# Transformer layer: cross-attention, gated scan attention and mixture-of-experts feed-forward

A Trainium2 kernel in raw Bass, and a series of changes to it. Each change is traced through the code, then its result is given.

Five engine programs run side by side and are ordered only by counting semaphores, some of which a prologue `sem_inc` starts above zero. A loop over `B` = 4 batches projects a 4096-row context into keys (split into three parts in `kp`) and values (`vall`). The sync engine then copies these per head into `kslot` and `vslot` for a pipelined softmax attention. Each batch goes on to a second attention weighted by scanned decays, whose `mix` matmuls collect in PSUM bank 7. After the batches, eight routed experts and a shared one run through two weight buffers `wT[0]` and `wT[1]`: the tensor engine transposes weights into PSUM banks 0 and 1, the scalar engine copies them to `wT[k]`, and the vector engine adds the down products from banks 6 and 7 into `x_sb`.

## The inputs

The reference program's inputs, by name, type and shape:

~~~text
x: float32 [4, 256, 256]
ctx_1024: float32 [4, 4096, 256]
mask_BxS2_bf0: bool [4, 4096]
L0_xattn_Wq: float32 [256, 256]
L0_xattn_bq: float32 [256]
L0_xattn_Wkv: float32 [256, 512]
L0_xattn_bkv: float32 [512]
L0_xattn_Wout: float32 [256, 256]
L0_xattn_bout: float32 [256]
L0_attn_Wq: float32 [256, 256]
L0_attn_Wk: float32 [256, 256]
L0_attn_Wv: float32 [256, 256]
L0_attn_Wo: float32 [256, 256]
L0_attn_W_gamma: float32 [16]
L0_attn_b_gamma: float32 [16]
L0_attn_W_lambda: float32 [16]
L0_attn_b_lambda: float32 [16]
L0_ffn_gate_w: float32 [8, 256]
L0_ffn_wg: float32 [8, 128, 256]
L0_ffn_wu: float32 [8, 128, 256]
L0_ffn_wd: float32 [8, 256, 128]
L0_ffn_sg: float32 [128, 256]
L0_ffn_su: float32 [128, 256]
L0_ffn_sd: float32 [256, 128]
~~~

## The kernel

This version passes the check below. Parts that the changes do not touch are left out, as marked.

~~~python
from contextlib import ExitStack
import concourse.bass as bass
import concourse.mybir as mybir
from concourse.bass import ds
F32 = mybir.dt.float32
BF16 = mybir.dt.bfloat16
U8 = mybir.dt.uint8
ALU = mybir.AluOpType
ACT = mybir.ActivationFunctionType
AX = mybir.AxisListType
P = 128
B, T, D = 4, 256, 256
S = 4096
H, HD = 16, 16
NC = D // P
NQ = T // P
NT = B * NQ
CH = 512
NCH = S // CH
KT = S // P
ROWS = 6 * HD
UNITS = 8
TASKS = 16
HPB = 4
LEAD = 22
SCALE = HD ** -0.5
LN_EPS = 1e-5
NORM_EPS2 = 1e-24
E, F = 8, 128
WEIGHTS_LOADED = 16 * 16
KEY_STATS = 10
K_PARTS = (0, 0, 0, 1, 1, 2)
Q_PARTS = (2, 1, 0, 1, 0, 0)
LOADS = 12 * 16
def build(nc, x, ctx_, mask, Wq, bq, Wkv, bkv, Wout, bout, Aq, Ak, Av, Ao, W_g, b_g, W_l, b_l,
          gate_w, wg, wu, wd, sg, su, sd, out):
    with ExitStack() as top:
        sems = {}
        def sem(name):
            if name not in sems:
                sems[name] = top.enter_context(nc.semaphore(name))
            return sems[name]
        def sb(name, shape, dt=F32, scope=top):
            return scope.enter_context(nc.sbuf_tensor(name, shape, dt))
        ps = top.enter_context(nc.psum_tensor("ps", [P, 8, 512], F32))
        rho_dram = nc.dram_tensor("rho_scratch", [H, T], F32)
# ... lines 47 to 134 left out
        NCK = 2 * NCH
        @block.sync
        def _(sp):
# ... lines 138 to 153 left out
            with sp.Fori(0, B) as b:
                for c in range(NCH):
                    sp.wait_ge(sem("ctx_transposed"), b * NCH + (c + 1))
                    sp.dma_start(ctx_raw[c % 2][:, :, :], ctx_v[:, ds(b * NCH + c, 1), :, :].rearrange(
                        "p o t d -> p (o t) d")).then_inc(sem(f"ctx_loaded{c % 2}"), 16)
                sp.wait_ge(sem("k_low"), b * NCK + NCK)
                sp.wait_ge(sem("mask_ready"), 1)
                for s in range(4):
                    sp.dma_start(kslot[s][96:97, :].rearrange("o (c k) -> o c k", k=P),
                                 mrow[:, ds(b, 1), :].rearrange("c o k -> c (o k)")).then_inc(sem(f"k_loaded{s}"), 16)
                def load_keys(h):
                    slot, g, p0 = h % 4, h // 8, HD * (h % 8)
                    if h >= 4:
                        sp.wait_ge(sem("s2_done"), b * (H * UNITS) + (h - 3) * UNITS)
                    done = sem(f"k_loaded{slot}")
                    kd, qd = kslot[slot], qslot[slot]
                    for r, part in enumerate(K_PARTS):
                        sp.dma_start(kd[r * HD:(r + 1) * HD, :], kp[p0:p0 + HD, g, part, :]).then_inc(done, 16)
                    for r, part in enumerate(Q_PARTS):
                        sp.dma_start(qd[r * HD:(r + 1) * HD, :], qp[p0:p0 + HD, g, part, ds(b * T, T)]).then_inc(done, 16)
                def load_values(h):
                    if h < 2:
                        sp.wait_ge(sem("v_evacuated"), b * NCK + NCK)
                    else:
                        sp.wait_ge(sem("pv_done"), b * (H * UNITS) + (h - 1) * UNITS + 2)
                    sp.dma_start(vslot[h % 2][:, :, :], vall[:, h, :, :]).then_inc(sem(f"v_loaded{h % 2}"), 16)
                for h in range(4):
                    load_keys(h)
# ... lines 182 to 197 left out
            def load_expert(i, buf, g3, u3, d3):
                sp.wait_ge(sem("w_transposed"), i + 1)
                done = sem(f"w_loaded{buf}")
                sp.dma_start(wraw[buf][:, 0, :], g3).then_inc(done, 16)
                sp.dma_start(wraw[buf][:, 1, :], u3).then_inc(done, 16)
                sp.dma_start(wraw[buf][:, 2, :].rearrange("p (c f) -> p c f", c=NC),
                             d3.rearrange("(c p) f -> p c f", p=P)).then_inc(done, 16)
# ... lines 205 to 217 left out
        def _(pool):
            pool.sem_inc(sem("mt_parts"), 8)
            pool.memset(ident[:, :], 0.0).then_inc(sem("pool_const"), 1)
            pool.memset(identb[:, :], 0.0).then_inc(sem("pool_const"), 1)
# ... lines 222 to 236 left out
            def inverse_root(name, dst, src, need, w):
                pool.wait_ge(sem(name + "_var"), need)
                pool.tensor_tensor(dst, src, mhalf[:, 0:w], ALU.pow).then_inc(sem(name + "_root"), 1)
            inverse_root("ln1", rstd[:, :], veps[:, :], 1, NT)
            with pool.Fori(0, B) as b:
                def split_max(Hn, par):
                    pool.wait_ge(sem("nm_ready"), Hn + 3)
                    pool.wait_ge(sem("mt_transposed"), Hn + 1)
                    pool.sem_inc(sem("pool_past"), 1)
                    part = sem("mt_parts")
                    pool.tensor_copy(mt[:, par, :, 1], nm[:, par, :]).then_inc(part, 1)
                    pool.wait_ge(part, Hn * 4 + 9)
                    pool.tensor_tensor(nmr[:, :], nm[:, par, :], mt[:, par, :, 1], ALU.subtract).then_inc(part, 1)
                    pool.wait_ge(part, Hn * 4 + 10)
                    pool.sem_inc(sem("pool_past"), 1)
                    pool.tensor_copy(mt[:, par, :, 2], nmr[:, :]).then_inc(part, 1)
                    pool.wait_ge(part, Hn * 4 + 11)
# ... lines 254 to 259 left out
                pool.wait_ge(sem("scan_done"), b * 4 + 4)
                pool.sem_inc(sem("pool_past"), 1)
                pool.memset(vall[:, :, :, HD], 1.0).then_inc(sem("slot_ones"), 1)
            inverse_root("ln3", rstd[:, :], veps[:, :], 1, NT)
            pool.wait_ge(sem("x2_ready"), B)
            pool.memset(lower[:, :, :], 1.0).then_inc(sem("lower0"), 1)
            pool.wait_ge(sem("lower0"), 1)
            pool.affine_select(out=lower[:, :, :], in_=lower[:, :, :], compare_op=ALU.is_gt, fill=0.0, base=0,
                               pattern=[[1, E], [-1, E]], channel_multiplier=0).then_inc(sem("lower_ready"), 1)
        @block.tensor
        def _(pe):
            def transpose(dst, src, idt, **k):
                return pe.matmul(dst, src, idt, start=True, stop=True, is_transpose=True, **k)
            def transpose_all(name, src):
                for c in range(NC):
                    for half in range(2):
                        for i in range(4):
                            t = half * 4 + i
                            pe.wait_ge(sem(name + "_normed"), t + 1)
                            m = transpose(ps[:, 2 * c + half, i * P:(i + 1) * P], src[:, t, c * P:(c + 1) * P], ident[:, :])
                        m.then_inc(sem(name + "_turned"), 1)
            pe.sem_inc(sem("ctx_transposed"), 2)
            pe.sem_inc(sem("pv_done"), 2)
            pe.sem_inc(sem("accT_done"), 1)
            pe.sem_inc(sem("mt_transposed"), 2)
            pe.sem_inc(sem("w_transposed"), 2)
            pe.wait_ge(sem("ident_ready"), 4)
            transpose_all("ln1", sxn)
            pe.wait_ge(sem("weights_loaded"), WEIGHTS_LOADED)
            for i in range(4):
                for dc in range(NC):
                    for ec in range(NC):
                        m = transpose(ps[:, 4 + i, dc * D + ec * P:dc * D + (ec + 1) * P],
                                      araw[:, i, ec, dc * P:(dc + 1) * P], ident[:, :])
                m.then_inc(sem("a_turned"), 1)
            pe.wait_ge(sem("ln1T_ready"), 4)
            pe.wait_ge(sem("a_ready"), 4)
            for g in range(2):
                for half in range(2):
                    i = 2 * g + half
                    for c in range(NC):
                        m = pe.matmul(ps[:, 4 + i, :], wq_sb[:, c, g * P:(g + 1) * P],
                                      sxnT[:, c, half * 512:(half + 1) * 512], start=c == 0, stop=c == NC - 1)
                    m.then_inc(sem("q_proj"), 1)
            pe.wait_ge(sem("q_low"), 4)
            pe.wait_ge(sem("acc_zero"), 1)
            with pe.Fori(0, B) as b:
                def turn(c):
                    pe.wait_ge(sem(f"ctx_loaded{c % 2}"), b * (8 * NCH) + 16 * (c // 2 + 1))
                    if c:
                        pe.wait_ge(sem("ctxT_ready"), b * NCH + c)
                    for dc in range(NC):
                        for t in range(4):
                            m = transpose(ps[:, dc, t * P:(t + 1) * P], ctx_raw[c % 2][:, t, dc * P:(dc + 1) * P], ident[:, :])
                    m.then_inc(sem("ctx_transposed"), 1)
                def project(c):
                    pe.wait_ge(sem("ctxT_ready"), b * NCH + (c + 1))
                    for g in range(2):
                        if c:
                            pe.wait_ge(sem("k_rest"), b * NCK + (2 * c - 1 + g))
                        for dc in range(NC):
                            m = pe.matmul(ps[:, 2 + g, :], wkv_sb[:, dc, g * P:(g + 1) * P], ctxT[c % 2][:, dc, :],
                                          start=dc == 0, stop=dc == NC - 1)
                        m.then_inc(sem("k_proj"), 1)
                    for pair in range(2):
                        if c:
                            pe.wait_ge(sem("v_evacuated"), b * NCK + (2 * c - 1 + pair))
                        for j in range(2):
                            t = 2 * pair + j
# ... lines 329 to 333 left out
                for c in range(NCH):
                    if c + 1 < NCH:
                        turn(c + 1)
                    project(c)
                pe.wait_ge(sem("v_evacuated"), b * NCK + NCK)
                pe.wait_ge(sem("k_rest"), b * NCK + NCK)
                pe.wait_ge(sem("slot_ones"), b + 9)
                def max_task(H0, i, hh0):
                    hh, k = divmod(i, TASKS)
                    kc, qt = divmod(k, NQ)
                    slot = hh % 4
                    if k == 0:
                        pe.wait_ge(sem(f"k_loaded{slot}"), b * (4 * LOADS + 16) + hh0 * (LOADS // 4) + (16 + LOADS * (hh // 4 + 1)))
                    pe.wait_ge(sem("max_read"), H0 * TASKS + (i + 1))
                    pe.matmul(ps[:, 4 + i % 2, :], qslot[slot][0:ROWS + 1, qt * P:(qt + 1) * P],
                              kslot[slot][0:ROWS + 1, kc * 512:(kc + 1) * 512], start=True, stop=True
                              ).then_inc(sem("s1_done"), 1)
                def turn_max(H0, hh):
                    pe.wait_ge(sem("mt_parts"), H0 * 4 + (4 * hh + 12))
                    pe.wait_ge(sem("o_reduced"), H0 + (hh + 1))
                    bank = ps[96:100, 6 + hh % 2, 0:P].bitcast(BF16)
                    for qt in range(NQ):
                        m = transpose(bank[:, qt * P:(qt + 1) * P], mt[:, hh % 2, qt, :], identb[:, :], tile_position=(0, 96))
                    m.then_inc(sem("mt_transposed"), 1)
                def steps(H0, hh0, lo, hi, first=False, last=False):
                    for s in range(lo, hi):
                        hh, u = divmod(s, UNITS)
                        slot = hh % 4
                        live = not (last and s >= HPB * UNITS)
                        if live:
                            if u == 0:
# ... lines 365 to 370 left out
                            m.then_inc(sem("s2_done"), 1)
                        tasks = [i for i in (LEAD + 2 * s, LEAD + 2 * s + 1) if not (last and i >= HPB * TASKS)]
                        if tasks:
                            max_task(H0, tasks[0], hh0)
                        if not (first and s == 0) and s <= (HPB * UNITS if last else hi):
                            weigh(H0, hh0, s - 1)
                        if tasks:
                            max_task(H0, tasks[1], hh0)
                        if u == 2 and not (first and hh == 0):
                            pe.wait_ge(sem("acc_copied"), H0 + hh)
                            for qt in range(NQ):
                                m = transpose(ps[:, 6 + (hh - 1) % 2, T + qt * P:T + (qt + 1) * P], accS[:, qt * P:(qt + 1) * P], ident[:, :])
                            m.then_inc(sem("accT_done"), 1)
                        if u == 6 and live and not (last and hh == HPB - 1):
                            turn_max(H0, hh + 1)
                def weigh(H0, hh0, s):
                    hh, u = divmod(s, UNITS)
                    pe.wait_ge(sem("exp_done"), H0 * UNITS + (s + 3))
                    if u == 0:
                        pe.wait_ge(sem("o_reduced"), H0 + (hh + 1))
                        pe.wait_ge(sem(f"v_loaded{hh % 2}"), b * (H * 8) + hh0 * 8 + 16 * (hh // 2 + 1))
                    for j in range(4):
                        m = pe.matmul(ps[32 * j:32 * j + HD + 1, 6 + hh % 2, 0:T], vslot[hh % 2][:, 4 * u + j, :],
                                      pT[s % 2][:, j, :], start=u == 0, stop=u == UNITS - 1, tile_position=(0, 32 * j))
                    m.then_inc(sem("pv_done"), 1)
# ... lines 396 to 451 left out
                def mix(m):
# ... lines 453 to 455 left out
                    for j in range(2):
# ... lines 457 to 462 left out
                        mm = pe.matmul(ps[:, 7, c1], w[:, h, T:T + P], kk[:, 1, col], start=False, stop=True)
                    mm.then_inc(sem("mixed"), 1)
                affinity(0)
                affinity(1)
# ... lines 467 to 475 left out
                pe.wait_ge(sem("oT_ready"), b * 2 + 2)
                for qt in range(NQ):
                    for c in range(NC):
                        m = pe.matmul(ps[:, 1, qt * D:(qt + 1) * D], yT[:, c, qt * P:(qt + 1) * P], aoT[:, c, :],
                                      start=c == 0, stop=c == NC - 1)
                m.then_inc(sem("y_proj"), 1)
                pe.wait_ge(sem("x2_ready"), b + 1)
            transpose_all("ln3", xn3)
            pe.wait_ge(sem("gate_loaded"), 16)
            for c in range(NC):
                m = transpose(ps[:, 4, c * E:(c + 1) * E], g_raw[:, c * P:(c + 1) * P], ident[0:E, 0:E])
            m.then_inc(sem("gate_turned"), 1)
            pe.wait_ge(sem("gate_ready"), 1)
            pe.wait_ge(sem("ln3T_ready"), 4)
            for t in range(NT):
                for c in range(NC):
                    m = pe.matmul(ps[:, 5, t * E:(t + 1) * E], xn3T[:, c, t * P:(t + 1) * P], gT[:, c, :],
                                  start=c == 0, stop=c == NC - 1)
            m.then_inc(sem("logits"), 1)
            pe.wait_ge(sem("logits_read"), 1)
            def expert(e, k, nth):
                pe.wait_ge(sem(f"w_loaded{k}"), nth)
                if not (isinstance(e, int) and e == 0):
                    pe.wait_ge(sem("wT_ready"), e * 2)
                for i in range(2):
                    for c in range(NC):
                        transpose(ps[:, 0, (2 * i + c) * P:(2 * i + c + 1) * P], wraw[k][:, i, c * P:(c + 1) * P], ident[:, :])
                for c in range(NC):
                    m = transpose(ps[:, 1, c * P:(c + 1) * P], wraw[k][:, 2, c * P:(c + 1) * P], ident[:, :])
                m.then_inc(sem("w_transposed"), 1)
                pe.wait_ge(sem("wT_ready"), e * 2 + 2)
                for half in range(2):
                    pe.wait_ge(sem("h_ready"), e * 2 + (half + 1))
                    for i in range(2):
                        for c in range(NC):
                            m = pe.matmul(ps[:, 2 + 2 * half + i, :], wT[k][:, i, c * P:(c + 1) * P],
                                          xn3T[:, c, half * 512:(half + 1) * 512], start=c == 0, stop=c == NC - 1)
                    m.then_inc(sem("gu_done"), 1)
                for t in range(NT):
                    pe.wait_ge(sem("h_ready"), e * 2 + (t // 4 + 3))
                    pe.wait_ge(sem("down_read"), e * NT + (t + 1))
                    pe.matmul(ps[:, 6 + t % 2, 0:D], hT[k][:, t * P:(t + 1) * P], wT[k][:, 2, :],
                              start=True, stop=True).then_inc(sem("down_done"), 1)
            with pe.Fori(0, E // 2) as e2:
                for k in range(2):
                    expert(e2 * 2 + k, k, e2 * 48 + 48)
            expert(E, 0, 48 * (E // 2 + 1))
        @block.scalar
        def _(act):
            def copy(dst, src):
                return act.activation(dst, src, ACT.Copy)
            act.sem_inc(sem("exp_done"), 2)
            for i in range(4):
                act.wait_ge(sem("ln1_turned"), i + 1)
                copy(sxnT[:, i // 2, (i % 2) * 512:(i % 2 + 1) * 512], ps[:, i, :]).then_inc(sem("ln1T_ready"), 1)
            for i, dst in enumerate((aqT, akT, avT, aoT)):
                act.wait_ge(sem("a_turned"), i + 1)
                if i % 2 == 0:
                    act.wait_ge(sem("a_zero"), 2)
                    for dc in range(NC):
                        m = copy(dst[:, dc, :, 0:HD], ps[:, 4 + i, dc * D:(dc + 1) * D].rearrange("p (h e) -> p h e", e=HD))
                else:
                    m = copy(dst[:, :, :], ps[:, 4 + i, :].rearrange("p (c e) -> p c e", c=NC))
                m.then_inc(sem("a_ready"), 1)
            for i in range(4):
                g, half = divmod(i, 2)
                cols = slice(half * 512, (half + 1) * 512)
                act.wait_ge(sem("q_proj"), i + 1)
                act.activation(qp[:, g, 0, cols], ps[:, 4 + i, :], ACT.Identity, bias=bq_col[:, g:g + 1]).then_inc(sem("q_high"), 1)
                act.wait_ge(sem("q_rest"), i + 1)
                copy(qp[:, g, 1, cols], r1[i % 2][:, :]).then_inc(sem("q_mid"), 1)
            act.wait_ge(sem("a_ready"), 4)
            with act.Fori(0, B) as b:
                def evacuate(c):
                    act.wait_ge(sem("ctx_transposed"), b * NCH + (c + 3))
                    if c >= 2:
                        act.wait_ge(sem("v_proj"), b * NCK + 2 * (c - 1))
                    copy(ctxT[c % 2][:, :, :], ps[:, 0:2, :]).then_inc(sem("ctxT_ready"), 1)
                for s in range(4):
                    act.wait_ge(sem(f"k_loaded{s}"), b * (4 * LOADS + 16))
                evacuate(0)
                for c in range(NCH):
                    cols = slice(c * CH, (c + 1) * CH)
                    if c + 1 < NCH:
                        evacuate(c + 1)
                    for g in range(2):
                        act.wait_ge(sem("k_proj"), b * NCK + (2 * c + g + 1))
                        act.activation(kp[:, g, 0, cols], ps[:, 2 + g, :], ACT.Identity, bias=bk_col[:, g:g + 1]).then_inc(sem("k_high"), 1)
                    for g in range(2):
                        act.wait_ge(sem("k_rest"), b * NCK + (2 * c + g + 1))
                        copy(kp[:, g, 1, cols], r1[g][:, :]).then_inc(sem("k_mid"), 1)
                def qrow(H0, hh):
                    act.wait_ge(sem("mt_transposed"), H0 + (hh + 3))
                    copy(qslot[hh % 4][96:100, :], ps[96:100, 6 + hh % 2, 0:P].bitcast(BF16)).then_inc(sem("qrow_ready"), 1)
                def steps(H0, lo, hi, first=False, last=False):
                    for s in range(lo, hi):
                        hh, u = divmod(s, UNITS)
                        live = not (last and s >= HPB * UNITS)
                        if live:
                            act.wait_ge(sem("s2_done"), H0 * UNITS + (s + 1))
                            act.wait_ge(sem("pv_done"), H0 * UNITS + (s + 1))
                            act.activation(pT[s % 2][:, :, :], ps[:, 2 * (s % 2):2 * (s % 2) + 2, :].rearrange(
                                "p a (j t) -> p (a j) t", j=2), ACT.Exp, scale=SCALE).then_inc(sem("exp_done"), 1)
                        if u == 0 and not (first and hh == 0):
                            act.wait_ge(sem("pv_done"), H0 * UNITS + (s + 2))
                            act.wait_ge(sem("accT_done"), H0 + hh)
                            copy(accS[:, :], ps[:, 6 + (hh - 1) % 2, 0:T]).then_inc(sem("acc_copied"), 1)
                        if u == 6 and live and not (last and hh == HPB - 1):
                            qrow(H0, hh + 1)
                Hb = b * H
                qrow(Hb, 0)
                steps(Hb, 0, 4, first=True)
                with act.Fori(0, H // HPB - 1) as g:
                    steps(Hb + g * HPB, 4, 36)
                steps(Hb + (H - HPB), 4, 36, last=True)
                act.wait_ge(sem("on_turned"), b + 1)
                copy(oT[:, :, :], ps[:, 0, :].rearrange("p (c t) -> p c t", c=NC)).then_inc(sem("oT_ready"), 1)
                act.wait_ge(sem("xn_turned"), b + 1)
                copy(xnT[:, :, :], ps[:, 2, :].rearrange("p (c t) -> p c t", c=NC)).then_inc(sem("xnT_ready"), 1)
                act.wait_ge(sem("rk_proj"), b + 1)
                copy(k_sb[:, :, :], ps[:, 3, :].rearrange("p (q e) -> p q e", q=NQ)).then_inc(sem("rk_ready"), 1)
                for hg in range(4):
                    act.wait_ge(sem("qv_proj"), b * 4 + (hg + 1))
                    copy(qv[:, hg, :, :], ps[:, 4 + hg, :].rearrange("p (i t) -> p i t", i=2)).then_inc(sem("qv_ready"), 1)
                act.wait_ge(sem("gates"), b * 2 + 2)
                act.activation(sm["eg"][:, :], sm["ug"][:, :], ACT.Exp, scale=-1.0).then_inc(sem("gate_exp"), 1)
                act.activation(sm["el"][:, :], sm["ul"][:, :], ACT.Exp).then_inc(sem("gate_exp"), 1)
                act.wait_ge(sem("rho_turned"), b + 1)
                copy(rhoT[:, :], ps[0:NQ * H, 0, 0:P]).then_inc(sem("rhoT_ready"), 1)
                act.wait_ge(sem("mixed"), b * 8 + 8)
                copy(y_sb[:, :, :], ps[:, 7, :].rearrange("p (q e) -> p q e", q=NQ)).then_inc(sem("y_ready"), 1)
                act.wait_ge(sem("y_turned"), b + 1)
                copy(yT[:, :, :], ps[:, 0, :].rearrange("p (c t) -> p c t", c=NC)).then_inc(sem("oT_ready"), 1)
            for i in range(4):
                act.wait_ge(sem("ln3_turned"), i + 1)
                copy(xn3T[:, i // 2, (i % 2) * 512:(i % 2 + 1) * 512], ps[:, i, :]).then_inc(sem("ln3T_ready"), 1)
            act.wait_ge(sem("gate_turned"), 1)
            copy(gT[:, :, :], ps[:, 4, 0:NC * E].rearrange("p (c e) -> p c e", c=NC)).then_inc(sem("gate_ready"), 1)
            act.wait_ge(sem("lg_shifted"), 1)
            act.activation(pr[:, :, :], lg[:, :, :], ACT.Exp).then_inc(sem("lg_exp"), 1)
            def expert(e, k):
                act.wait_ge(sem("w_transposed"), e + 3)
                act.wait_ge(sem("down_done"), e * NT)
                copy(wT[k][:, 0:2, :], ps[:, 0, :].rearrange("p (i f) -> p i f", i=2)).then_inc(sem("wT_ready"), 1)
                copy(wT[k][:, 2, :], ps[:, 1, 0:D]).then_inc(sem("wT_ready"), 1)
                for half in range(2):
                    act.wait_ge(sem("gu_done"), e * 2 + (half + 1))
                    act.wait_ge(sem("h_ready"), e * 2 + (half + 1))
                    act.activation(silu[half][:, :], ps[:, 2 + 2 * half, :], ACT.Silu).then_inc(sem("silu_done"), 1)
            with act.Fori(0, E // 2) as e2:
                for k in range(2):
                    expert(e2 * 2 + k, k)
            expert(E, 0)
        @block.vector
        def _(dve):
            def normalise(name, n, src, dst, base, lane):
                for t in range(n):
                    dve.bn_stats(stats[:, t, :], src[:, t, :]).then_inc(sem(name + "_stats"), 1)
                dve.wait_ge(sem(name + "_stats"), base * n + n)
                dve.sem_inc(sem("dve_past"), 1)
                for t in range(n):
                    dve.bn_aggr(mv[:, t, :], stats[:, t, :]).then_inc(sem(name + "_aggr"), 1)
                dve.wait_ge(sem(name + "_aggr"), base * n + n)
                dve.tensor_scalar(veps[:, 0:n], mv[:, 0:n, 1], LN_EPS, None, ALU.add).then_inc(sem(name + "_var"), 1)
                refine(name, rstd[:, 0:n], veps[:, 0:n], newt[:, 0:n], base)
# ... lines 641 to 643 left out
            def refine(name, y, v, tmp, base):
                step = sem(name + "_newton")
                dve.wait_ge(sem(name + "_root"), base + 1)
                dve.tensor_tensor(tmp, y, y, ALU.mult).then_inc(step, 1)
                dve.wait_ge(step, base * 4 + 1)
                dve.tensor_tensor(tmp, tmp, v, ALU.mult).then_inc(step, 1)
                dve.wait_ge(step, base * 4 + 2)
                dve.tensor_scalar(tmp, tmp, -0.5, 1.5, ALU.mult, ALU.add).then_inc(step, 1)
                dve.wait_ge(step, base * 4 + 3)
                dve.tensor_tensor(y, y, tmp, ALU.mult).then_inc(step, 1)
                dve.wait_ge(step, base * 4 + 4)
            dve.sem_inc(sem("max_read"), 2)
            dve.sem_inc(sem("nm_ready"), 2)
            dve.sem_inc(sem("o_reduced"), 2)
            dve.sem_inc(sem("h_ready"), 2)
            dve.sem_inc(sem("down_read"), 2)
            for w in (aqT, avT):
                dve.memset(w[:, :, :, :], 0.0).then_inc(sem("a_zero"), 1)
            dve.wait_ge(sem("x_loaded"), 16)
            normalise("ln1", NT, x_sb, sxn, 0, 0)
            dve.wait_ge(sem("weights_loaded"), WEIGHTS_LOADED)
            dve.wait_ge(sem("ln1_normed"), NT)
            dve.tensor_tensor(x_sb[:, :, :], x_sb[:, :, :], bout_bc[:, :].unsqueeze(1).broadcast_to([P, NT, D]),
                              ALU.add).then_inc(sem("xb_ready"), 1)
            dve.tensor_scalar(mrow[:, :, :], mask_u8[:, :, :], -3e38, 10.0, ALU.mult, ALU.mult).then_inc(sem("mask_ready"), 1)
            for i in range(4):
                g, half = divmod(i, 2)
                cols = slice(half * 512, (half + 1) * 512)
                dve.wait_ge(sem("q_high"), i + 1)
                dve.scalar_tensor_tensor(out=r1[i % 2][:, :], in0=ps[:, 4 + i, :], scalar=bq_col[:, g:g + 1],
                                         in1=qp[:, g, 0, cols], op0=ALU.add, op1=ALU.subtract).then_inc(sem("q_rest"), 1)
                dve.wait_ge(sem("q_mid"), i + 1)
                dve.wait_ge(sem("q_rest"), i + 1)
                dve.tensor_tensor(qp[:, g, 2, cols], r1[i % 2][:, :], qp[:, g, 1, cols], ALU.subtract).then_inc(sem("q_low"), 1)
            dve.wait_ge(sem("q_rest"), 4)
            dve.wait_ge(sem("q_low"), 4)
            dve.memset(ps[:, 6:8, :], 0.0).then_inc(sem("acc_zero"), 1)
            with dve.Fori(0, B) as b:
                for s in range(2):
                    dve.wait_ge(sem(f"v_loaded{s}"), b * (H * 8))
                dve.wait_ge(sem("slot_ones"), b + 9)
                def values(c, pair):
                    dve.wait_ge(sem("v_proj"), b * NCK + (2 * c + pair + 1))
                    kt = 4 * c + 2 * pair
                    dve.tensor_tensor(vall[:, :, kt:kt + 2, 0:HD].rearrange("p h k e -> p k h e"),
                                      ps[:, 4 + pair, :].rearrange("p (k h e) -> p k h e", k=2, h=H),
                                      bv_bc[:, :].rearrange("p (h e) -> p h e", h=H).unsqueeze(1).broadcast_to([P, 2, H, HD]),
                                      ALU.add).then_inc(sem("v_evacuated"), 1)
                for c in range(NCH):
                    cols = slice(c * CH, (c + 1) * CH)
                    for g in range(2):
                        dve.wait_ge(sem("k_high"), b * NCK + (2 * c + g + 1))
                        dve.wait_ge(sem("k_low"), b * NCK + (2 * c - 1 + g if c else 0))
                        dve.scalar_tensor_tensor(out=r1[g][:, :], in0=ps[:, 2 + g, :], scalar=bk_col[:, g:g + 1],
                                                 in1=kp[:, g, 0, cols], op0=ALU.add, op1=ALU.subtract).then_inc(sem("k_rest"), 1)
                    values(c, 0)
                    for g in range(2):
                        dve.wait_ge(sem("k_mid"), b * NCK + (2 * c + g + 1))
                        dve.wait_ge(sem("k_rest"), b * NCK + (2 * c + g + 1))
                        dve.tensor_tensor(kp[:, g, 2, cols], r1[g][:, :], kp[:, g, 1, cols], ALU.subtract).then_inc(sem("k_low"), 1)
                    values(c, 1)
                def max_task(H0, i):
                    hh, k = divmod(i, TASKS)
                    kc, qt = divmod(k, NQ)
                    par = hh % 2
                    if k == 0:
                        dve.wait_ge(sem("nm_ready"), H0 + (hh + 1))
                    dve.wait_ge(sem("s1_done"), H0 * TASKS + (i + 1))
                    dve.tensor_reduce(pm[:, par, qt, kc:kc + 1], ps[:, 4 + i % 2, :], AX.X, ALU.max).then_inc(sem("max_read"), 1)
                    if k == TASKS - 1:
                        dve.wait_ge(sem("max_read"), H0 * TASKS + (i + 3))
                        dve.wait_ge(sem("mt_parts"), H0 * 4 + (hh * 4 + 4))
                        dve.tensor_reduce(nm[:, par, :], pm[:, par, :, :], AX.X, ALU.max, negate=True).then_inc(sem("nm_ready"), 1)
                def steps(H0, g0, lo, hi, first=False, last=False):
                    for s in range(lo, hi):
                        hh, u = divmod(s, UNITS)
                        for i in (LEAD + 2 * s, LEAD + 2 * s + 1):
                            if not (last and i >= HPB * TASKS):
                                max_task(H0, i)
                        if u == 3 and not (first and hh == 0):
                            dve.wait_ge(sem("accT_done"), H0 + (hh + 1))
                            dst = o_un[:, ds(g0 * (NQ * (HD + 1)) + (hh - 1) * NQ * (HD + 1), NQ * (HD + 1))]
                            dve.tensor_reduce(dst.rearrange("p (q c) -> p q c", q=NQ),
                                              ps[:, 6 + (hh - 1) % 2, T:2 * T].rearrange("p (q j c) -> p q c j", q=NQ, j=4)[:, :, 0:HD + 1, :],
                                              AX.X, ALU.add).then_inc(sem("o_reduced"), 1)
# ... lines 729 to 748 left out
                def chain(ins):
                    n[0] += 1
                    ins.then_inc(st, 1)
                    dve.wait_ge(st, b * KEY_STATS + n[0])
# ... lines 753 to 777 left out
                def scan(hg):
                    dve.wait_ge(sem(f"rows_loaded{hg}"), b * 32 + 32)
                    if hg >= 2:
                        dve.wait_ge(sem("mixed"), b * 8 + 2 * (hg - 1))
                    r = rows[:, 4 * hg:4 * hg + 4, :]
                    dve.memset(r[:, :, 0:T + 1:T], 0.0).then_inc(sem("rows_cut"), 1)
                    dve.wait_ge(sem("rows_cut"), b * 4 + (hg + 1))
                    flat = lambda t: t.rearrange("p h t -> p (h t)")
                    dve.tensor_tensor_scan(flat(dec[hg % 2][:, :, :]), flat(r), flat(starts[:, :, :]), 0.0,
                                           ALU.mult, ALU.add).then_inc(sem("scan_done"), 1)
                def weight(m):
                    hg, bank = m // 2, 1 + 2 * (m % 3)
                    dve.wait_ge(sem("affinity"), b * 16 + 2 * (m + 1))
                    dve.wait_ge(sem("scan_done"), b * 4 + (hg + 1))
                    w = dec[hg % 2][:, 2 * (m % 2):2 * (m % 2) + 2, :]
                    dve.tensor_tensor(w, w, ps[:, bank:bank + 2, 0:T + P], ALU.mult).then_inc(sem("weighted"), 1)
# ... lines 794 to 803 left out
            def chain(ins):
                n[0] += 1
                ins.then_inc(st, 1)
                dve.wait_ge(st, n[0])
# ... lines 808 to 814 left out
            chain(dve.tensor_reduce(sum8[:, :], pr[:, :, :], AX.X, ALU.add))
            chain(dve.reciprocal(sum8[:, :], sum8[:, :]))
            chain(dve.tensor_tensor(pr[:, :, :], pr[:, :, :], over_e(sum8), ALU.mult))
            other = lambda t: pr[:, t, :].unsqueeze(1).broadcast_to([P, E, E])
            own = lambda t: pr[:, t, :].unsqueeze(2).broadcast_to([P, E, E])
            dve.wait_ge(sem("lower_ready"), 1)
            for t in range(NT):
                dve.tensor_tensor(ahead[:, t, :, :], other(t), own(t), ALU.is_gt).then_inc(sem("ahead"), 1)
                dve.tensor_tensor(tie[:, t, :, :], other(t), own(t), ALU.is_equal).then_inc(sem("ahead"), 1)
            dve.wait_ge(sem("ahead"), 2 * NT)
            flat2 = lambda t: t[:, :, :, :].rearrange("p t e f -> p t (e f)")
            chain(dve.tensor_tensor(flat2(tie), flat2(tie), lower[:, :, :].rearrange("p e f -> p (e f)").unsqueeze(1).broadcast_to([P, NT, E * E]), ALU.mult))
            chain(dve.tensor_tensor(flat2(ahead), flat2(ahead), flat2(tie), ALU.add))
            chain(dve.tensor_reduce(rank[:, :, :], ahead[:, :, :, :], AX.X, ALU.add))
            chain(dve.scalar_tensor_tensor(out=cw[:, :, :].rearrange("p e t -> p t e"), in0=rank[:, :, :], scalar=1.5,
                                           in1=pr[:, :, :], op0=ALU.is_lt, op1=ALU.mult))
            def expert(e, k, shared=False):
                if not shared:
                    dve.wait_ge(sem("down_read"), e * NT + 2)
                    dve.tensor_copy(cwe[k][:, :], cw[:, ds(e, 1), :].rearrange("p o t -> p (o t)")).then_inc(sem("cwe_ready"), 1)
                for half in range(2):
                    dve.wait_ge(sem("silu_done"), e * 2 + (half + 1))
                    dve.wait_ge(sem("down_done"), e * NT)
                    dve.tensor_tensor(hT[k][:, half * 512:(half + 1) * 512], silu[half][:, :], ps[:, 3 + 2 * half, :],
                                      ALU.mult).then_inc(sem("h_ready"), 1)
                for t in range(NT):
                    dve.wait_ge(sem("down_done"), e * NT + (t + 1))
                    if not shared:
                        if t == 0:
                            dve.wait_ge(sem("cwe_ready"), e + 1)
                        dve.scalar_tensor_tensor(out=x_sb[:, t, :], in0=ps[:, 6 + t % 2, 0:D], scalar=cwe[k][:, t:t + 1],
                                                 in1=x_sb[:, t, :], op0=ALU.mult, op1=ALU.add).then_inc(sem("down_read"), 1)
                    else:
                        dve.tensor_tensor(x_sb[:, t, :], x_sb[:, t, :], ps[:, 6 + t % 2, 0:D], ALU.add).then_inc(sem("down_read"), 1)
            with dve.Fori(0, E // 2) as e2:
                for k in range(2):
                    expert(e2 * 2 + k, k)
            expert(E, 0, shared=True)
_INS = ['x', 'ctx_1024', 'mask_BxS2_bf0', 'L0_xattn_Wq', 'L0_xattn_bq', 'L0_xattn_Wkv', 'L0_xattn_bkv', 'L0_xattn_Wout',
        'L0_xattn_bout', 'L0_attn_Wq', 'L0_attn_Wk', 'L0_attn_Wv', 'L0_attn_Wo', 'L0_attn_W_gamma', 'L0_attn_b_gamma',
        'L0_attn_W_lambda', 'L0_attn_b_lambda', 'L0_ffn_gate_w', 'L0_ffn_wg', 'L0_ffn_wu', 'L0_ffn_wd', 'L0_ffn_sg',
        'L0_ffn_su', 'L0_ffn_sd']
def kernel(**inputs):
    import numpy as np
    import concourse.bacc as bacc
    from concourse.bass_utils import run_bass_kernel_spmd
    nc = bacc.Bacc("TRN2", target_bir_lowering=False, num_devices=1)
    arrays, args = {}, []
    for name in _INS:
        a = np.ascontiguousarray(inputs[name])
        arrays[f"in_{name}_dram"] = a
        args.append(nc.dram_tensor(f"in_{name}_dram", a.shape, mybir.dt.from_np(a.dtype), kind="ExternalInput").ap())
    o = nc.dram_tensor("out_0_dram", (B, T, D), F32, kind="ExternalOutput").ap()
# ... lines 868 to 871 left out
~~~

## The check

Each version is built for the chip and then run in the instruction-level simulator with its race detector on. The run must end, and the outputs must be finite and agree with the reference within bounds. A version can fail by a data race (a PSUM bank conflict among them), a semaphore race, a deadlock, NaN or inf, wrong values, a read of memory that it has not written, or a refusal by the build. The simulator fills memory that was never written with NaN and refuses most reads of bytes that still belong to an earlier tile.

## Change 1, to the kernel above

~~~diff
--- before.py
+++ after.py
@@ -283,6 +283,7 @@
             pe.sem_inc(sem("accT_done"), 1)
             pe.sem_inc(sem("mt_transposed"), 2)
             pe.sem_inc(sem("w_transposed"), 2)
+            pe.sem_inc(sem("down_done"), NT)
             pe.wait_ge(sem("ident_ready"), 4)
             transpose_all("ln1", sxn)
             pe.wait_ge(sem("weights_loaded"), WEIGHTS_LOADED)
@@ -495,15 +496,14 @@
             pe.wait_ge(sem("logits_read"), 1)
             def expert(e, k, nth):
                 pe.wait_ge(sem(f"w_loaded{k}"), nth)
-                if not (isinstance(e, int) and e == 0):
-                    pe.wait_ge(sem("wT_ready"), e * 2)
+                pe.wait_ge(sem("wT_ready"), e * 2 + 2)
                 for i in range(2):
                     for c in range(NC):
                         transpose(ps[:, 0, (2 * i + c) * P:(2 * i + c + 1) * P], wraw[k][:, i, c * P:(c + 1) * P], ident[:, :])
                 for c in range(NC):
                     m = transpose(ps[:, 1, c * P:(c + 1) * P], wraw[k][:, 2, c * P:(c + 1) * P], ident[:, :])
                 m.then_inc(sem("w_transposed"), 1)
-                pe.wait_ge(sem("wT_ready"), e * 2 + 2)
+                pe.wait_ge(sem("wT_ready"), e * 2 + 4)
                 for half in range(2):
                     pe.wait_ge(sem("h_ready"), e * 2 + (half + 1))
                     for i in range(2):
@@ -525,6 +525,7 @@
             def copy(dst, src):
                 return act.activation(dst, src, ACT.Copy)
             act.sem_inc(sem("exp_done"), 2)
+            act.sem_inc(sem("wT_ready"), 2)
             for i in range(4):
                 act.wait_ge(sem("ln1_turned"), i + 1)
                 copy(sxnT[:, i // 2, (i % 2) * 512:(i % 2 + 1) * 512], ps[:, i, :]).then_inc(sem("ln1T_ready"), 1)
@@ -551,8 +552,6 @@
                     if c >= 2:
                         act.wait_ge(sem("v_proj"), b * NCK + 2 * (c - 1))
                     copy(ctxT[c % 2][:, :, :], ps[:, 0:2, :]).then_inc(sem("ctxT_ready"), 1)
-                for s in range(4):
-                    act.wait_ge(sem(f"k_loaded{s}"), b * (4 * LOADS + 16))
                 evacuate(0)
                 for c in range(NCH):
                     cols = slice(c * CH, (c + 1) * CH)
@@ -615,7 +614,7 @@
             act.activation(pr[:, :, :], lg[:, :, :], ACT.Exp).then_inc(sem("lg_exp"), 1)
             def expert(e, k):
                 act.wait_ge(sem("w_transposed"), e + 3)
-                act.wait_ge(sem("down_done"), e * NT)
+                act.wait_ge(sem("down_done"), e * NT + NT)
                 copy(wT[k][:, 0:2, :], ps[:, 0, :].rearrange("p (i f) -> p i f", i=2)).then_inc(sem("wT_ready"), 1)
                 copy(wT[k][:, 2, :], ps[:, 1, 0:D]).then_inc(sem("wT_ready"), 1)
                 for half in range(2):
@@ -679,8 +678,6 @@
             dve.wait_ge(sem("q_low"), 4)
             dve.memset(ps[:, 6:8, :], 0.0).then_inc(sem("acc_zero"), 1)
             with dve.Fori(0, B) as b:
-                for s in range(2):
-                    dve.wait_ge(sem(f"v_loaded{s}"), b * (H * 8))
                 dve.wait_ge(sem("slot_ones"), b + 9)
                 def values(c, pair):
                     dve.wait_ge(sem("v_proj"), b * NCK + (2 * c + pair + 1))
@@ -693,7 +690,8 @@
                     cols = slice(c * CH, (c + 1) * CH)
                     for g in range(2):
                         dve.wait_ge(sem("k_high"), b * NCK + (2 * c + g + 1))
-                        dve.wait_ge(sem("k_low"), b * NCK + (2 * c - 1 + g if c else 0))
+                        if c:
+                            dve.wait_ge(sem("k_low"), b * NCK + (2 * c - 1 + g))
                         dve.scalar_tensor_tensor(out=r1[g][:, :], in0=ps[:, 2 + g, :], scalar=bk_col[:, g:g + 1],
                                                  in1=kp[:, g, 0, cols], op0=ALU.add, op1=ALU.subtract).then_inc(sem("k_rest"), 1)
                     values(c, 0)
@@ -834,11 +832,11 @@
                     dve.tensor_copy(cwe[k][:, :], cw[:, ds(e, 1), :].rearrange("p o t -> p (o t)")).then_inc(sem("cwe_ready"), 1)
                 for half in range(2):
                     dve.wait_ge(sem("silu_done"), e * 2 + (half + 1))
-                    dve.wait_ge(sem("down_done"), e * NT)
+                    dve.wait_ge(sem("down_done"), e * NT + NT)
                     dve.tensor_tensor(hT[k][:, half * 512:(half + 1) * 512], silu[half][:, :], ps[:, 3 + 2 * half, :],
                                       ALU.mult).then_inc(sem("h_ready"), 1)
                 for t in range(NT):
-                    dve.wait_ge(sem("down_done"), e * NT + (t + 1))
+                    dve.wait_ge(sem("down_done"), e * NT + (NT + t + 1))
                     if not shared:
                         if t == 0:
                             dve.wait_ge(sem("cwe_ready"), e + 1)
~~~

The change seeds `down_done` with `NT` and `wT_ready` with 2, raises the waits on both by those amounts, and removes the batch-start waits on `k_loaded`, `v_loaded` and `k_low`. Two things are to be checked: whether every wait on a seeded semaphore still stands for the same finished instruction, and whether `kp`, `vall` and `r1` are rewritten only after the previous batch's readers have finished.

`NT` is 8, so `down_done` starts at 8 and `wT_ready` at 2. The three printed `down_done` waits rise by 8 and both `wT_ready` waits by 2. `e * 2 + 2` is the seed plus the copies of experts 0 to `e - 1`; `e * 2 + 4` adds expert `e`'s. The dropped guard never skipped anything: `e` is a loop expression or 8. Each wait still stands for the same instruction.

Per batch a `k_loaded` semaphore gains 16 + 4 * 192 = 784 and a `v_loaded` semaphore 8 * 16 = 128. In batch `b - 1`, `max_task` for heads 12 to 15 waits for `b * 784` and `weigh` for heads 14 and 15 for `b * 128`. The tensor engine issues batch `b`'s `project` behind those waits. `kp` is written after its `k_proj`, and the vector engine writes `vall` and `r1` after the resulting `k_high`, so at those writes every DMA out of `kp` and `vall` has landed.

The 784 includes the mask-row DMA, issued behind `sp.wait_ge(sem("k_low"), b * NCK + NCK)`. All 16 subtractions reading `r1`, each behind its `k_mid`, have therefore finished.

Verdict: it passes the check.

Result: the version passed the check.

## Change 2, to the kernel above

~~~diff
--- before.py
+++ after.py
@@ -283,6 +283,7 @@
             pe.sem_inc(sem("accT_done"), 1)
             pe.sem_inc(sem("mt_transposed"), 2)
             pe.sem_inc(sem("w_transposed"), 2)
+            pe.sem_inc(sem("down_done"), NT)
             pe.wait_ge(sem("ident_ready"), 4)
             transpose_all("ln1", sxn)
             pe.wait_ge(sem("weights_loaded"), WEIGHTS_LOADED)
@@ -503,7 +504,7 @@
                 for c in range(NC):
                     m = transpose(ps[:, 1, c * P:(c + 1) * P], wraw[k][:, 2, c * P:(c + 1) * P], ident[:, :])
                 m.then_inc(sem("w_transposed"), 1)
-                pe.wait_ge(sem("wT_ready"), e * 2 + 2)
+                pe.wait_ge(sem("wT_ready"), e * 2 + 4)
                 for half in range(2):
                     pe.wait_ge(sem("h_ready"), e * 2 + (half + 1))
                     for i in range(2):
@@ -525,6 +526,7 @@
             def copy(dst, src):
                 return act.activation(dst, src, ACT.Copy)
             act.sem_inc(sem("exp_done"), 2)
+            act.sem_inc(sem("wT_ready"), 2)
             for i in range(4):
                 act.wait_ge(sem("ln1_turned"), i + 1)
                 copy(sxnT[:, i // 2, (i % 2) * 512:(i % 2 + 1) * 512], ps[:, i, :]).then_inc(sem("ln1T_ready"), 1)
@@ -834,11 +836,11 @@
                     dve.tensor_copy(cwe[k][:, :], cw[:, ds(e, 1), :].rearrange("p o t -> p (o t)")).then_inc(sem("cwe_ready"), 1)
                 for half in range(2):
                     dve.wait_ge(sem("silu_done"), e * 2 + (half + 1))
-                    dve.wait_ge(sem("down_done"), e * NT)
+                    dve.wait_ge(sem("down_done"), e * NT + NT)
                     dve.tensor_tensor(hT[k][:, half * 512:(half + 1) * 512], silu[half][:, :], ps[:, 3 + 2 * half, :],
                                       ALU.mult).then_inc(sem("h_ready"), 1)
                 for t in range(NT):
-                    dve.wait_ge(sem("down_done"), e * NT + (t + 1))
+                    dve.wait_ge(sem("down_done"), e * NT + (NT + t + 1))
                     if not shared:
                         if t == 0:
                             dve.wait_ge(sem("cwe_ready"), e + 1)
~~~

The change seeds `down_done` with `NT` and `wT_ready` with 2 and raises some, but not all, of the waits on them. Two things are to be checked: whether the scalar engine's `down_done` wait at `e * NT` keeps `wT[k]` intact until its last down matmul has read it, and whether PSUM banks 0 and 1 are overwritten by the transposes only after the previous expert's copies have read them.

`down_done` starts at `NT` = 8 and each expert's down matmuls add 8. The scalar engine's wait at `e * NT` is therefore met by the seed plus 8 * (`e` - 1) increments, which are those of experts 0 to `e - 2`; the Trainium skill's page "TensorE: Matmul & The Clock Gate" states that matmuls complete in program order. There are two buffers and `k` alternates, so the last reader of `wT[k]` is expert `e - 2`. For the shared expert, `e` = 8, the wait asks for 64 = 8 + 56, through expert 6, which used `wT[0]`. The overwrite comes after the last read.

The transposes' own wait, `e * 2`, now counts the seed 2 and the copies through expert `e - 2` only. Inside expert `e - 1`, however, the tensor engine has passed `pe.wait_ge(sem("wT_ready"), e * 2 + 4)`, which for that expert asks for `e * 2 + 2`: the seed and all `2 * e` copies of experts 0 to `e - 1`. Expert `e`'s transposes are issued behind it, so banks 0 and 1 have been read. Expert 0 starts behind `ln3T_ready` at 4.

Verdict: it passes the check.

Result: the version passed the check.

## Change 3, on top of change 1

~~~diff
--- before.py
+++ after.py
@@ -690,8 +690,7 @@
                     cols = slice(c * CH, (c + 1) * CH)
                     for g in range(2):
                         dve.wait_ge(sem("k_high"), b * NCK + (2 * c + g + 1))
-                        if c:
-                            dve.wait_ge(sem("k_low"), b * NCK + (2 * c - 1 + g))
+                        dve.wait_ge(sem("k_low"), b * NCK + (2 * c - 1 + g if c else 0))
                         dve.scalar_tensor_tensor(out=r1[g][:, :], in0=ps[:, 2 + g, :], scalar=bk_col[:, g:g + 1],
                                                  in1=kp[:, g, 0, cols], op0=ALU.add, op1=ALU.subtract).then_inc(sem("k_rest"), 1)
                     values(c, 0)
~~~

The change replaces the `k_low` wait guarded by `if c:` with an unconditional one whose threshold at `c == 0` is `b * NCK`. Two things are to be checked: whether that threshold is reached by `k_low` increments issued ahead of the wait in every batch, and whether `r1[g]` is rewritten only after the subtraction into `kp[:, g, 2, cols]` that reads it has finished.

`k_low` is incremented by the vector engine itself, once per `c` and `g`: 8 chunks times 2, which is `NCK` = 16 per batch. At `c == 0` the bracket gives 0 and the wait asks for `b * NCK`. All of those increments belong to subtractions in batches 0 to `b - 1`, which stand earlier in the same program, and batch 0 asks for 0. Each subtraction needs `k_mid`, whose copy waits for the `k_rest` of its own chunk, issued earlier. The threshold can always be reached.

`r1[g]` is read by the scalar engine's `copy(kp[:, g, 1, cols], r1[g][:, :])` and by the subtraction into `kp[:, g, 2, cols]`. The subtraction waits for `k_mid`, so its own `k_low` increment covers both reads.

For `c` above 0 the wait asks for `2 * c - 1 + g`: for `g` = 0 that is everything through chunk `c - 1`, group 0, and for `g` = 1 it adds group 1. At `c == 0`, `b * NCK` covers the whole previous batch. Before batch 0, `dve.wait_ge(sem("q_low"), 4)` covers the query use of `r1`. Each rewrite follows its reads.

Verdict: it passes the check.

Result: the version passed the check.

## Change 4, on top of change 1

~~~diff
--- before.py
+++ after.py
@@ -496,7 +496,8 @@
             pe.wait_ge(sem("logits_read"), 1)
             def expert(e, k, nth):
                 pe.wait_ge(sem(f"w_loaded{k}"), nth)
-                pe.wait_ge(sem("wT_ready"), e * 2 + 2)
+                if not (isinstance(e, int) and e == 0):
+                    pe.wait_ge(sem("wT_ready"), e * 2)
                 for i in range(2):
                     for c in range(NC):
                         transpose(ps[:, 0, (2 * i + c) * P:(2 * i + c + 1) * P], wraw[k][:, i, c * P:(c + 1) * P], ident[:, :])
~~~

The change lowers the tensor engine's first `wT_ready` wait in `expert` from `e * 2 + 2` to `e * 2` and skips it for a literal zero `e`. Two things are to be checked: whether the transposes write PSUM banks 0 and 1 only after the previous expert's copies have read them, and whether the wait at `e * 2 + 4` holds the matmuls until expert `e`'s copies into `wT[k]` have finished.

The transposes write banks 0 and 1, and the scalar engine's two copies per expert read them, each adding 1 to `wT_ready` on top of the seed 2. The lowered wait, `e * 2`, is met by the seed and the copies through expert `e - 2`. What covers expert `e - 1` stands earlier in the tensor engine's program: during that expert it passed the wait written `e * 2 + 4`, whose value there is `(e - 1) * 2 + 4` = `e * 2 + 2`. That is 2 plus the `2 * e` copies of experts 0 to `e - 1`, so both banks were read before expert `e`'s transposes are issued. The guard skips nothing, because `e` is a loop expression or the integer 8. Expert 0 follows `pe.wait_ge(sem("ln3T_ready"), 4)`, which covers the earlier reads of these banks.

For the matmuls of expert `e`, `e * 2 + 4` equals the seed 2 plus `2 * (e + 1)` copies. Only `2 * e` come from earlier experts, so both copies into `wT[k]` must have finished. They wait for `w_transposed`, raised ahead of this wait, and `down_done` at `e * NT + NT`, reached by expert `e - 1`.

Verdict: it passes the check.

Result: the version passed the check.

## Change 5, on top of change 1

~~~diff
--- before.py
+++ after.py
@@ -601,7 +601,7 @@
                 act.activation(sm["el"][:, :], sm["ul"][:, :], ACT.Exp).then_inc(sem("gate_exp"), 1)
                 act.wait_ge(sem("rho_turned"), b + 1)
                 copy(rhoT[:, :], ps[0:NQ * H, 0, 0:P]).then_inc(sem("rhoT_ready"), 1)
-                act.wait_ge(sem("mixed"), b * 8 + 8)
+                act.wait_ge(sem("mixed"), b * 4 + 4)
                 copy(y_sb[:, :, :], ps[:, 7, :].rearrange("p (q e) -> p q e", q=NQ)).then_inc(sem("y_ready"), 1)
                 act.wait_ge(sem("y_turned"), b + 1)
                 copy(yT[:, :, :], ps[:, 0, :].rearrange("p (c t) -> p c t", c=NC)).then_inc(sem("oT_ready"), 1)
@@ -614,7 +614,7 @@
             act.activation(pr[:, :, :], lg[:, :, :], ACT.Exp).then_inc(sem("lg_exp"), 1)
             def expert(e, k):
                 act.wait_ge(sem("w_transposed"), e + 3)
-                act.wait_ge(sem("down_done"), e * NT + NT)
+                act.wait_ge(sem("down_done"), e * NT)
                 copy(wT[k][:, 0:2, :], ps[:, 0, :].rearrange("p (i f) -> p i f", i=2)).then_inc(sem("wT_ready"), 1)
                 copy(wT[k][:, 2, :], ps[:, 1, 0:D]).then_inc(sem("wT_ready"), 1)
                 for half in range(2):
~~~

The change lowers the scalar engine's `mixed` wait from `b * 8 + 8` to `b * 4 + 4` and its `down_done` wait from `e * NT + NT` to `e * NT`. Two things are to be checked: whether the copy into `y_sb` reads PSUM bank 7 only after all the batch's `mix` matmuls have finished, and whether `wT[k]` is overwritten only after the down matmuls that read it have finished.

Each `mix` call ends in `mm.then_inc(sem("mixed"), 1)` after serving two of the `H` = 16 heads, so a batch adds 8; the wait `b * 8 + 2 * (hg - 1)` in `scan` counts the same way. Every call writes pieces of bank 7 through `ps[:, 7, c1]`. In batch 0 the scalar engine now waits for `mixed` at 4, which the first four calls reach, `mix(0)` to `mix(3)`.

The copy then reads the whole of `ps[:, 7, :]` while `mix(4)`, for heads 8 and 9, may be writing the same bank and partitions. The scalar engine's preceding waits, `rho_turned` among them, stand for no later `mix` call. The read and that write are unordered: a bank collision, and `y_sb` is taken before eight heads have been mixed. In batch 1 the threshold is 8, which batch 0 alone supplies.

`wT[k]` is safe. In the version it starts from, `down_done` is seeded with 8, so `e * NT` stands for the down matmuls through expert `e - 2`, the last reader of that one of the two buffers. The race is at bank 7, in batch 0.

Verdict: it fails with a data race.

Result: the version failed with a data race.

~~~text
PsumBankConflict: PSUM bank conflict (core 0): Activation READ(ps) and the earlier PE WRITE(ps) both use PSUM bank 7, partitions 0-31, and nothing orders them: the earlier instruction is PE instruction #1635 and engine Activation is only synchronized with PE instructions through #1625. Two engines may not access one 2048-byte PSUM bank within the same 32-partition quadrant at the same time, reads included and whether or not their bytes overlap (here partitions 0-127 on PE and 0-127 on Activation): the bank is one single-ported RAM per partition and the hardware does not arbitrate. On trn2 the NEFF runs to completion and NRT reports TRAINIUM_NC_ERROR_TYPE_PSUM_COLLISION (NRT_EXEC_COMPLETED_WITH_ERR, code 1004), a colliding read can return corrupted data and a colliding Activation or DVE write is mostly dropped; measured for every pairing of a PE write, an Activation read or write and a DVE read or write in one block, clean across quadrants and across banks. Order the two with a semaphore wait, or put them on different banks. (neuron-cc's scheduler fences such pairs, in a pass concourse does not run; Tile serializes the accesses to each PSUM bank.)
[cut]
~~~
